# A change to a kernel

A Trainium2 kernel in raw Bass. Each change is traced through the code before it is run; then its result is given, and at the end why.

## The inputs

From the reference program:

~~~python
kernel_name = 'mk_dlrm_tower_d1_rec_r8_7016a3'
~~~

The reference program's inputs, by name, type and shape:

~~~text
dense_ctx: float32 [1024, 16]
ids: int32 [1024, 39]
tbl_0: float32 [1250, 16]
tbl_1: float32 [1000, 16]
tbl_2: float32 [12500, 16]
tbl_3: float32 [1250, 16]
tbl_4: float32 [125000, 16]
tbl_5: float32 [12500, 16]
tbl_6: float32 [1250, 16]
tbl_7: float32 [1250, 16]
tbl_8: float32 [1250, 16]
tbl_9: float32 [1250, 16]
tbl_10: float32 [1000, 16]
tbl_11: float32 [1250, 16]
tbl_12: float32 [1000, 16]
tbl_13: float32 [125000, 16]
tbl_14: float32 [1000, 16]
tbl_15: float32 [125000, 16]
tbl_16: float32 [1250, 16]
tbl_17: float32 [1250, 16]
tbl_18: float32 [12500, 16]
tbl_19: float32 [125000, 16]
tbl_20: float32 [12500, 16]
tbl_21: float32 [12500, 16]
tbl_22: float32 [1250, 16]
tbl_23: float32 [1000, 16]
tbl_24: float32 [1250, 16]
tbl_25: float32 [1000, 16]
tbl_26: float32 [1250, 16]
tbl_27: float32 [125000, 16]
tbl_28: float32 [12500, 16]
tbl_29: float32 [1000, 16]
tbl_30: float32 [1000, 16]
tbl_31: float32 [1000, 16]
tbl_32: float32 [12500, 16]
tbl_33: float32 [1250, 16]
tbl_34: float32 [1250, 16]
tbl_35: float32 [125000, 16]
tbl_36: float32 [125000, 16]
tbl_37: float32 [1250, 16]
tbl_38: float32 [1000, 16]
W_top1: float32 [272, 512]
b_top1: float32 [512]
W_top2: float32 [512, 256]
b_top2: float32 [256]
W_top3: float32 [256, 1]
L0_rec_w0: float32 [39, 39, 128]
L0_rec_w1: float32 [39, 64, 128]
L0_rec_w2: float32 [39, 64, 128]
L0_rec_b0: float32 [128]
L0_rec_b1: float32 [128]
L0_rec_b2: float32 [128]
~~~

## The kernel

This version passes the check below. Lines that stand in the diff are not repeated here, as marked.

~~~python
from contextlib import ExitStack
# ... lines 2 to 7 stand in the diff
AX_X = mybir.AxisListType.X
P = 128
FIELDS = 39
DIM = 16
# ... lines 12 to 22 stand in the diff
LAST_SLOTS = SAMPLES - (GROUPS - 1) * SLOTS
ROTATIONS = FIELDS // 2 + 1
C0 = -(-ROTATIONS // GROUPS)
# ... lines 26 to 45 stand in the diff
        def sb(name, shape, dt=F32):
            return ctx.enter_context(nc.sbuf_tensor(name, shape, dt))
        def sem(name):
            return ctx.enter_context(nc.semaphore(name))
        x0_dram = nc.dram_tensor("x0_rows", [TILES, 2 * FIELDS, TILE], F32, kind="Internal").ap()
        ids_sb = sb("ids_sb", [GP, TILES * SLOTS], I32)
        offsets_sb = sb("offsets_sb", [GP, SLOTS], I32)
        rows_sb = sb("rows_sb", [GP, SLOTS], I32)
        gathered = sb("gathered", [GP, SLOTS * DIM])
# ... lines 55 to 69 stand in the diff
        z = sb("z", [P, 2, BATCH])
        ctx_sb = sb("ctx_sb", [CTX, BATCH])
        wt1_sb = sb("wt1_sb", [P, 2, H1])
        wt1c_sb = sb("wt1c_sb", [CTX, H1])
        wt2_sb = sb("wt2_sb", [P, M1, H2])
# ... lines 75 to 102 stand in the diff
        direct1_ready = sem("direct1_ready")
        direct2_ready = sem("direct2_ready")
        sum01_done = sem("sum01_done")
        sum2_done = sem("sum2_done")
        h1_done = sem("h1_done")
        h1_ready = sem("h1_ready")
        h2_done = sem("h2_done")
        h2_ready = sem("h2_ready")
# ... lines 111 to 204 stand in the diff
        @block.vector
# ... lines 206 to 248 stand in the diff
                dve.wait_ge(direct0_ready, t + 1)
                dve.wait_ge(direct1_ready, t + 1)
                sum_dims(z[:, 0, bass.ds(t * SAMPLES, SAMPLES)], direct01[:, :]).then_inc(sum01_done, 1)
            def sum2(t):
                dve.wait_ge(direct2_ready, t + 2)
# ... lines 254 to 309 stand in the diff
            pe.wait_ge(sum2_done, TILES + 1)
            for n in range(NH):
                cols = slice(BANK * n, BANK * (n + 1))
                for m in range(M1):
                    outs = slice(P * m, P * (m + 1))
                    nc.tensor.matmul(ps[:, M1 * n + m, :], wt1_sb[:, 0, outs], z[:, 0, cols], start=True, stop=False)
                    nc.tensor.matmul(ps[:, M1 * n + m, :], wt1_sb[:, 1, outs], z[:, 1, cols], start=False, stop=False)
                    nc.tensor.matmul(ps[:, M1 * n + m, :], wt1c_sb[:, outs], ctx_sb[:, cols],
                                     start=False, stop=True).then_inc(h1_done, 1)
            for n in range(NH):
                for m in range(M2):
                    pe.wait_ge(h1_ready, M1 * (n + 1))
                    for c in range(M1):
                        mm = nc.tensor.matmul(ps[:, M1 * n + m, :], wt2_sb[:, c, P * m:P * (m + 1)],
                                              h1[:, c, BANK * n:BANK * (n + 1)], start=(c == 0), stop=(c == M1 - 1))
                    mm.then_inc(h2_done, 1)
            for n in range(NH):
                pe.wait_ge(h2_ready, M2 * (n + 1))
                for c in range(M2):
                    mm = nc.tensor.matmul(ps[0:1, n, :], wt3_sb[:, c:c + 1], h2[:, c, BANK * n:BANK * (n + 1)],
                                          start=(c == 0), stop=(c == M2 - 1))
                mm.then_inc(y_done, 1)
        @block.scalar
# ... lines 333 to 364 stand in the diff
                    act.wait_ge(h1_done, M1 * n + m + 1)
                    relu(h1[:, m, BANK * n:BANK * (n + 1)], ps[:, M1 * n + m, :], bt1_sb[:, m:m + 1]).then_inc(h1_ready, 1)
            for n in range(NH):
                for m in range(M2):
                    act.wait_ge(h2_done, M2 * n + m + 1)
                    relu(h2[:, m, BANK * n:BANK * (n + 1)], ps[:, M1 * n + m, :], bt2_sb[:, m:m + 1]).then_inc(h2_ready, 1)
def kernel(**inputs):
    import numpy as np
    import concourse.bacc as bacc
    from concourse.bass_utils import run_bass_kernel_spmd
    a = {k: np.asarray(v) for k, v in inputs.items()}
    tables = [a[f"tbl_{f}"] for f in range(FIELDS)]
    starts = np.cumsum([0] + [t.shape[0] for t in tables[:-1]]).astype(np.int32)
    sample = np.minimum(np.arange(GROUPS)[:, None] * SLOTS + np.arange(SLOTS)[None, :], SAMPLES - 1)
    ids = a["ids"].reshape(TILES, SAMPLES, FIELDS)[:, sample, :]
    ids = ids.transpose(1, 3, 0, 2).reshape(GP, TILES * SLOTS)
    offsets = np.broadcast_to(np.tile(starts, GROUPS)[:, None], (GP, SLOTS))
    i = np.arange(FIELDS)[None, :]
    k = (i + np.arange(ROTATIONS)[:, None]) % FIELDS
    w0 = a["L0_rec_w0"]
    host = {
        "table": np.concatenate(tables, axis=0),
        "ids": ids, "offsets": offsets,
        "ctx_t": a["dense_ctx"].T,
        "w0a": w0[i, k], "w0b": w0[k, i],
        "w1": a["L0_rec_w1"].reshape(FIELDS * HALF, SIZE),
        "w2": a["L0_rec_w2"].reshape(FIELDS * HALF, SIZE),
        "b0": a["L0_rec_b0"], "b1": a["L0_rec_b1"], "b2": a["L0_rec_b2"],
        "wt1": a["W_top1"], "bt1": a["b_top1"].reshape(M1, P).T,
        "wt2": a["W_top2"], "bt2": a["b_top2"].reshape(M2, P).T,
        "wt3": a["W_top3"].reshape(M2, P).T,
    }
    host = {k_: np.ascontiguousarray(v) for k_, v in host.items()}
    nc = bacc.Bacc("TRN2", target_bir_lowering=False, num_devices=1)
    args = [nc.dram_tensor(k_, v.shape, mybir.dt.from_np(v.dtype), kind="ExternalInput").ap() for k_, v in host.items()]
    args.append(nc.dram_tensor("out", (BATCH, 1), F32, kind="ExternalOutput").ap())
    tower(nc, *args)
    result = run_bass_kernel_spmd(nc, [host], core_ids=[0])
    return result.results[0]["out"]
~~~

## The check

Each version is built for the chip and then run in the instruction-level simulator with its race detector on. The run must end, and the outputs must be finite and agree with the reference within bounds. A version can fail by a data race, a semaphore race, a deadlock, NaN or inf, wrong values, a read of memory that it has not written, or a refusal by the build. The simulator fills memory that was never written with NaN and refuses most reads of bytes that still belong to an earlier tile. The race detector takes semaphore waits and drains, with what follows from them, as order. Queue order serves between TensorE's matmuls and transposes, except in the row-tile case below; on another engine it does not order a compute instruction's write after an earlier compute instruction's read, whatever the distance. It also counts as data races, when nothing orders them, two engines on one PSUM bank and 32-partition quadrant, reads included; two matmuls from different row tiles of one tiling mode into one bank and quadrant; and two Pool instructions in which different Q7 cores both read or both write the same 16 partitions, the cores being counted from each operand's start partition. A wait on an engine's compute instruction covers its earlier compute instructions. Most reads of SBUF or PSUM bytes last written under another tensor's name are refused, padding included.

## Change 1, to the kernel above

~~~diff
--- before.py
+++ after.py
@@ -2,6 +2,7 @@
 import concourse.bass as bass
 from concourse import mybir
 F32 = mybir.dt.float32
+F32R = mybir.dt.float32r
 I32 = mybir.dt.int32
 ALU = mybir.AluOpType
 ACT = mybir.ActivationFunctionType
@@ -12,11 +13,9 @@
 BATCH = 1024
 SIZE = 128
 HALF = SIZE // 2
-TILE = 1024
+TILE = 512
 SAMPLES = TILE // DIM
 TILES = BATCH // SAMPLES
-BANK = 512
-NB = TILE // BANK
 GROUPS = P // FIELDS
 GP = GROUPS * FIELDS
 SLOTS = -(-SAMPLES // GROUPS)
@@ -26,20 +25,32 @@
 C0_ROWS = [FIELDS * min(GROUPS, ROTATIONS - GROUPS * c) for c in range(C0)]
 C1 = -(-FIELDS // 2)
 C1_ROWS = [HALF * min(2, FIELDS - 2 * c) for c in range(C1)]
-PAIR = 2
-PAIRS0 = -(-C0 // PAIR)
-PAIRS1 = -(-C1 // PAIR)
-PAIRS_TILE = PAIRS0 + 2 * PAIRS1
-RING = 3
-SPREAD = 4
-SPREADS = -(-C1 // SPREAD)
-PREP = PAIRS0 + PAIRS1
-assert PAIRS_TILE % RING == 0
+UNIT = 4
+NATIVE, OWN, POOL = range(3)
+UNITS0 = [(OWN, 0, 4), (NATIVE, 4, C0)]
+UNITS1 = [(POOL, 0, 4), (NATIVE, 12, 16), (OWN, 4, 8), (POOL, 8, 12), (NATIVE, 16, C1)]
+SPLIT0 = 4
+SPLIT1 = 12
+TAKEN0 = [1, 0]
+TAKEN1 = [1, 0, 4, 2, 3]
+AHEAD = len(UNITS0) + len(UNITS1)
+TURN = len(UNITS0) + 2 * len(UNITS1)
+AT0, AT2, AT1 = AHEAD, AHEAD + len(UNITS0), AHEAD + len(UNITS0) + len(UNITS1)
+ORDER = UNITS0 + UNITS1 + UNITS0 + UNITS1 + UNITS1
+ORDER_END = UNITS0 + UNITS1 + UNITS1
+RING = 4
+POOL_RING = 2
+assert TURN % RING == 0
+def count(kind, n, t=0, order=ORDER):
+    return sum(u[0] == kind for u in order[:n]) + t * sum(u[0] == kind for u in ORDER[AHEAD:])
+def count_split(n, t=0, order=ORDER):
+    return count(OWN, n, t, order) + count(POOL, n, t, order)
 H1 = 512
 H2 = 256
 CTX = 16
 M1 = H1 // P
 M2 = H2 // P
+BANK = 512
 NH = BATCH // BANK
 def tower(nc, table, ids, offsets, ctx_t, w0a, w0b, w1, w2, b0, b1, b2, wt1, bt1, wt2, bt2, wt3, out):
     with ExitStack() as ctx:
@@ -55,15 +66,22 @@
         x0_rep = sb("x0_rep", [GP, TILE])
         x0_rot = sb("x0_rot", [GP, C0, TILE])
         x0_spread = sb("x0_spread", [P, C1, TILE])
-        prod = sb("prod", [P, RING, PAIR, TILE])
-        x1 = sb("x1", [P, TILE])
-        x2 = sb("x2", [P, TILE])
+        prod = sb("prod", [P, RING, UNIT, TILE])
+        own_hi = sb("own_hi", [P, UNIT, TILE], F32R)
+        own_lo = sb("own_lo", [P, UNIT, TILE], F32R)
+        pool_hi = sb("pool_hi", [P, POOL_RING, UNIT, TILE], F32R)
+        pool_lo = sb("pool_lo", [P, POOL_RING, UNIT, TILE], F32R)
         direct01 = sb("direct01", [P, TILE])
         direct2 = sb("direct2", [P, TILE])
         w0_sb = sb("w0_sb", [GP, C0, SIZE])
-        w0b_sb = sb("w0b_sb", [GP, C0, SIZE])
-        w1_sb = sb("w1_sb", [P, C1, SIZE])
-        w2_sb = sb("w2_sb", [P, C1, SIZE])
+        w1_sb = sb("w1_sb", [P, C1 - SPLIT1, SIZE])
+        w2_sb = sb("w2_sb", [P, C1 - SPLIT1, SIZE])
+        w0_hi = sb("w0_hi", [GP, SPLIT0, SIZE], F32R)
+        w0_lo = sb("w0_lo", [GP, SPLIT0, SIZE], F32R)
+        w1_hi = sb("w1_hi", [P, SPLIT1, SIZE], F32R)
+        w1_lo = sb("w1_lo", [P, SPLIT1, SIZE], F32R)
+        w2_hi = sb("w2_hi", [P, SPLIT1, SIZE], F32R)
+        w2_lo = sb("w2_lo", [P, SPLIT1, SIZE], F32R)
         b0_sb = sb("b0_sb", [P, 1])
         b1_sb = sb("b1_sb", [P, 1])
         b2_sb = sb("b2_sb", [P, 1])
@@ -75,28 +93,43 @@
         wt3_sb = sb("wt3_sb", [P, M2])
         bt1_sb = sb("bt1_sb", [P, M1])
         bt2_sb = sb("bt2_sb", [P, M2])
-        h1 = x0_spread[:, 0:M1, :]
-        h2 = x0_spread[:, M1:M1 + M2, :]
-        y = x0_spread[0:1, M1 + M2, :]
+        def staged(slot, rows, chunks):
+            return prod[0:rows, slot, :, :].rearrange("p u n -> p (u n)")[:, 0:chunks * SIZE].rearrange(
+                "p (c s) -> p c s", s=SIZE)
+        w1_staged, w2_staged, w0b_staged = staged(0, P, SPLIT1), staged(1, P, SPLIT1), staged(2, GP, C0)
+        spread_flat = x0_spread[:, :, :].rearrange("p c n -> p (c n)")
+        h1 = spread_flat[:, 0:M1 * BATCH].rearrange("p (m n) -> p m n", m=M1)
+        h2 = spread_flat[:, M1 * BATCH:(M1 + M2) * BATCH].rearrange("p (m n) -> p m n", m=M2)
+        y = spread_flat[0:1, (M1 + M2) * BATCH:(M1 + M2 + 1) * BATCH]
         ps = ctx.enter_context(nc.psum_tensor("ps", [P, 8, BANK], F32))
-        ps0, ps1, ps2 = (ps[:, NB * i:NB * i + NB, :] for i in range(3))
+        ps0, ps1, ps2 = (ps[:, i, :] for i in range(3))
+        rep_ps = ps[0:GP, 3, :]
+        x1 = ps[:, 4, :]
+        x2 = ps[:, 5, :]
         ids_loaded = sem("ids_loaded")
         rows_ready = sem("rows_ready")
         rows_seen = sem("rows_seen")
         tile_gathered = sem("tile_gathered")
         x0_written = sem("x0_written")
         rep_loaded = sem("rep_loaded")
+        rep_ready = sem("rep_ready")
         rot_loaded = sem("rot_loaded")
-        spread_loaded = [sem(f"spread_loaded{i}") for i in range(SPREADS)]
-        w0_zeroed = sem("w0_zeroed")
+        spread_loaded = [sem(f"spread_loaded{i}") for i in range(len(UNITS1))]
         w0_loaded = sem("w0_loaded")
+        w0b_loaded = sem("w0b_loaded")
+        w0b_zeroed = sem("w0b_zeroed")
         w0_ready = sem("w0_ready")
         w1_loaded = sem("w1_loaded")
         w2_loaded = sem("w2_loaded")
+        whi_ready = sem("whi_ready")
+        wlo_ready = sem("wlo_ready")
         biases_loaded = sem("biases_loaded")
         top_loaded = sem("top_loaded")
         prod_ready = sem("prod_ready")
-        prod_used = sem("prod_used")
+        hi_ready = sem("hi_ready")
+        own_lo_ready = sem("own_lo_ready")
+        pool_lo_ready = sem("pool_lo_ready")
+        used = {NATIVE: sem("native_used"), OWN: sem("own_used"), POOL: sem("pool_used")}
         x1_ready = sem("x1_ready")
         x2_ready = sem("x2_ready")
         direct0_ready = sem("direct0_ready")
@@ -111,94 +144,121 @@
         y_done = sem("y_done")
         y_ready = sem("y_ready")
         out_written = sem("out_written")
-        def end0(tile):
-            return PREP + (tile - 1) * PAIRS_TILE + PAIRS0
-        def end1(tile):
-            return PREP + tile * PAIRS_TILE
-        def end2(tile):
-            return end0(tile + 1) + PAIRS1
         block = ctx.enter_context(nc.Block())
         @block.gpsimd
         def _(pool):
-            pool.wait_ge(ids_loaded, 32)
-            def gather_tile(t):
+            def low_parts(n, t, order=ORDER):
+                nth = count(POOL, n, 0, order)
+                c = order[n][2] - order[n][1]
+                pool.wait_ge(hi_ready, count_split(n + 1, t, order))
+                nc.gpsimd.tensor_tensor(pool_lo[:, nth % POOL_RING, 0:c, :], prod[:, n % RING, 0:c, :],
+                                        pool_hi[:, nth % POOL_RING, 0:c, :].bitcast(F32), ALU.subtract
+                                        ).then_inc(pool_lo_ready, 1)
+            def look_up(t):
                 nc.gpsimd.tensor_tensor(rows_sb[:], ids_sb[:, bass.ds(t * SLOTS, SLOTS)], offsets_sb[:],
                                         ALU.add).then_inc(rows_ready, 1)
                 pool.wait_ge(rows_ready, t + 1)
                 pool.sem_inc(rows_seen, 1)
-                for j in range(SLOTS):
+            def gather(first, end):
+                for j in range(first, end):
                     nc.gpsimd.indirect_dma_start(
                         gathered[:, DIM * j:DIM * (j + 1)], None, table[:, :],
                         bass.IndirectOffsetOnAxis(ap=rows_sb[:, j:j + 1], axis=0),
                     ).then_inc(tile_gathered, 16)
-                pool.wait_ge(tile_gathered, 16 * SLOTS * (t + 1))
-                for r in range(GROUPS):
-                    n = DIM * (SLOTS if r < GROUPS - 1 else LAST_SLOTS)
-                    src = gathered[FIELDS * r:FIELDS * (r + 1), 0:n]
-                    for twice in range(2):
-                        dst = bass.AP(tensor=x0_dram.tensor,
-                                      offset=t * (2 * FIELDS * TILE) + (twice * FIELDS * TILE + r * SLOTS * DIM),
-                                      ap=[[TILE, FIELDS], [1, n]])
-                        pool.dma_start(dst, src).then_inc(x0_written, 16)
-                pool.wait_ge(x0_written, 16 * 2 * GROUPS * (t + 1))
-            with pool.Fori(0, TILES) as t:
-                gather_tile(t)
+            pool.wait_ge(ids_loaded, 32)
+            look_up(0)
+            gather(0, SLOTS)
+            pool.wait_ge(x0_written, 16 * 2 * GROUPS)
+            look_up(1)
+            gather(0, SLOTS)
+            low_parts(2, 0)
+            low_parts(5, 0)
+            with pool.Fori(0, TILES - 2) as t:
+                low_parts(AT2, t)
+                pool.wait_ge(x0_written, 16 * 2 * GROUPS * (t + 2))
+                look_up(t + 2)
+                gather(0, 4)
+                low_parts(AT2 + 3, t)
+                gather(4, 8)
+                low_parts(AT1, t)
+                gather(8, SLOTS)
+                low_parts(AT1 + 3, t)
+            low_parts(AT2, TILES - 2)
+            low_parts(AT2 + 3, TILES - 2)
+            low_parts(AT1, TILES - 2)
+            low_parts(AT1 + 3, TILES - 2)
+            low_parts(AHEAD, TILES - 1, ORDER_END)
+            low_parts(AHEAD + 3, TILES - 1, ORDER_END)
         @block.sync
         def _(sp):
+            def group(g):
+                return slice(FIELDS * g, FIELDS * (g + 1)), -(-(ROTATIONS - g) // GROUPS)
             sp.dma_start(ids_sb[:], ids).then_inc(ids_loaded, 16)
             sp.dma_start(offsets_sb[:], offsets).then_inc(ids_loaded, 16)
             for g in range(GROUPS):
-                n = -(-(ROTATIONS - g) // GROUPS)
-                rows = slice(FIELDS * g, FIELDS * (g + 1))
+                rows, n = group(g)
                 sp.dma_start(w0_sb[rows, 0:n, :], w0a[g::GROUPS].rearrange("c i s -> i c s")).then_inc(w0_loaded, 16)
-            sp.wait_ge(w0_zeroed, 1)
+            sp.wait_ge(w0b_zeroed, 1)
             for g in range(GROUPS):
-                n = -(-(ROTATIONS - g) // GROUPS)
-                rows = slice(FIELDS * g, FIELDS * (g + 1))
+                rows, n = group(g)
                 first = 1 if g == 0 else 0
-                sp.dma_start(w0b_sb[rows, first:n, :],
-                             w0b[g + GROUPS * first::GROUPS].rearrange("c i s -> i c s")).then_inc(w0_loaded, 16)
+                sp.dma_start(w0b_staged[rows, first:n, :],
+                             w0b[g + GROUPS * first::GROUPS].rearrange("c i s -> i c s")).then_inc(w0b_loaded, 16)
+            for w, w_staged, w_sb, loaded in ((w1, w1_staged, w1_sb, w1_loaded), (w2, w2_staged, w2_sb, w2_loaded)):
+                whole = w[0:(C1 - 1) * P, :].rearrange("(c p) s -> p c s", p=P)
+                sp.dma_start(w_staged, whole[:, 0:SPLIT1, :]).then_inc(loaded, 16)
+                sp.dma_start(w_sb[:, 0:C1 - 1 - SPLIT1, :], whole[:, SPLIT1:, :]).then_inc(loaded, 16)
+                sp.dma_start(w_sb[0:HALF, C1 - 1 - SPLIT1, :], w[(C1 - 1) * P:, :]).then_inc(loaded, 16)
+            for b, b_sb in ((b0, b0_sb), (b1, b1_sb), (b2, b2_sb)):
+                sp.dma_start(b_sb[:], b.rearrange("(s a) -> s a", a=1)).then_inc(biases_loaded, 16)
             def x0_rows(t, first, pattern):
-                return bass.AP(tensor=x0_dram.tensor, offset=t * (2 * FIELDS * TILE) + first * TILE, ap=pattern)
+                return bass.AP(tensor=x0_dram.tensor, offset=t * (2 * FIELDS * TILE) + first, ap=pattern)
+            def write_x0(t):
+                sp.wait_ge(tile_gathered, 16 * SLOTS * (t + 1))
+                for r in range(GROUPS):
+                    n = DIM * (SLOTS if r < GROUPS - 1 else LAST_SLOTS)
+                    for twice in range(2):
+                        sp.dma_start(x0_rows(t, twice * FIELDS * TILE + r * SLOTS * DIM, [[TILE, FIELDS], [1, n]]),
+                                     gathered[FIELDS * r:FIELDS * (r + 1), 0:n]).then_inc(x0_written, 16)
             def load_rotations(t):
                 sp.wait_ge(x0_written, 16 * 2 * GROUPS * (t + 1))
                 for g in range(GROUPS):
-                    rows = slice(FIELDS * g, FIELDS * (g + 1))
-                    n = -(-(ROTATIONS - g) // GROUPS)
+                    rows, _ = group(g)
                     sp.dma_start(x0_rep[rows, :], x0_rows(t, 0, [[TILE, FIELDS], [1, TILE]])).then_inc(rep_loaded, 16)
+                for g in range(GROUPS):
+                    rows, n = group(g)
                     sp.dma_start(x0_rot[rows, 0:n, :],
-                                 x0_rows(t, g, [[TILE, FIELDS], [GROUPS * TILE, n], [1, TILE]])).then_inc(rot_loaded, 16)
+                                 x0_rows(t, g * TILE, [[TILE, FIELDS], [GROUPS * TILE, n], [1, TILE]])
+                                 ).then_inc(rot_loaded, 16)
             def load_spread(t, i):
-                c = SPREAD * i
+                _, c, end = UNITS1[i]
                 for g in range(2):
-                    n = min(SPREAD, (FIELDS - g + 1) // 2 - c)
+                    n = min(end, (FIELDS - g + 1) // 2) - c
                     sp.dma_start(x0_spread[HALF * g:HALF * (g + 1), c:c + n, :],
-                                 x0_rows(t, 2 * c + g, [[0, HALF], [2 * TILE, n], [1, TILE]])
+                                 x0_rows(t, (2 * c + g) * TILE, [[0, HALF], [2 * TILE, n], [1, TILE]])
                                  ).then_inc(spread_loaded[i], 16)
+            def load_tile(t):
+                sp.wait_ge(rep_ready, t + 1)
+                sp.wait_ge(prod_ready, t * TURN + (AT1 - TURN))
+                load_rotations(t + 1)
+                for i in range(len(UNITS1)):
+                    sp.wait_ge(prod_ready, t * TURN + (AT2 + i + 1))
+                    load_spread(t + 1, i)
+            write_x0(0)
             load_rotations(0)
-            for i in range(SPREADS):
+            for i in range(len(UNITS1)):
                 load_spread(0, i)
-                if i == 0:
-                    sp.dma_start(w1_sb[:, 0:C1 - 1, :],
-                                 w1[0:(C1 - 1) * P, :].rearrange("(c p) s -> p c s", p=P)).then_inc(w1_loaded, 16)
-                    sp.dma_start(w1_sb[0:HALF, C1 - 1, :], w1[(C1 - 1) * P:, :]).then_inc(w1_loaded, 16)
-                    for b, b_sb in ((b0, b0_sb), (b1, b1_sb), (b2, b2_sb)):
-                        sp.dma_start(b_sb[:], b.rearrange("(s a) -> s a", a=1)).then_inc(biases_loaded, 16)
-            sp.dma_start(w2_sb[:, 0:C1 - 1, :],
-                         w2[0:(C1 - 1) * P, :].rearrange("(c p) s -> p c s", p=P)).then_inc(w2_loaded, 16)
-            sp.dma_start(w2_sb[0:HALF, C1 - 1, :], w2[(C1 - 1) * P:, :]).then_inc(w2_loaded, 16)
+            write_x0(1)
             for dst, src in ((ctx_sb[:], ctx_t),
                              (wt1_sb[:], wt1[0:2 * P, :].rearrange("(c p) n -> p c n", p=P)),
                              (wt1c_sb[:], wt1[2 * P:, :]),
                              (wt2_sb[:], wt2.rearrange("(c p) n -> p c n", p=P)),
                              (wt3_sb[:], wt3), (bt1_sb[:], bt1), (bt2_sb[:], bt2)):
                 sp.dma_start(dst, src).then_inc(top_loaded, 16)
-            with sp.Fori(0, TILES - 1) as t:
-                sp.wait_ge(prod_ready, end1(t) - PAIRS1)
-                load_rotations(t + 1)
-                for i in range(SPREADS):
-                    sp.wait_ge(prod_ready, end0(t + 1) + min(SPREAD // PAIR * (i + 1), PAIRS1))
-                    load_spread(t + 1, i)
+            with sp.Fori(0, TILES - 2) as t:
+                load_tile(t)
+                write_x0(t + 2)
+            load_tile(TILES - 2)
             sp.wait_ge(y_ready, NH)
             sp.dma_start(out.rearrange("b a -> a b"), y).then_inc(out_written, 16)
             sp.wait_ge(out_written, 16)
@@ -206,43 +266,54 @@
         def _(dve):
             dve.sem_inc(sum01_done, 1)
             dve.sem_inc(sum2_done, 1)
-            nc.vector.memset(w0b_sb[:, 0, :], 0.0).then_inc(w0_zeroed, 1)
-            dve.wait_ge(w0_loaded, 16 * 2 * GROUPS)
-            nc.vector.tensor_tensor(w0_sb[:, 0:C0 - 1, :], w0_sb[:, 0:C0 - 1, :], w0b_sb[:, 0:C0 - 1, :],
+            nc.vector.memset(w0b_staged[:, 0, :], 0.0).then_inc(w0b_zeroed, 1)
+            dve.wait_ge(w0_loaded, 16 * GROUPS)
+            dve.wait_ge(w0b_loaded, 16 * GROUPS)
+            nc.vector.tensor_tensor(w0_sb[:, 0:C0 - 1, :], w0_sb[:, 0:C0 - 1, :], w0b_staged[:, 0:C0 - 1, :],
                                     ALU.add).then_inc(w0_ready, 1)
             rows = C0_ROWS[C0 - 1]
-            nc.vector.tensor_tensor(w0_sb[0:rows, C0 - 1, :], w0_sb[0:rows, C0 - 1, :], w0b_sb[0:rows, C0 - 1, :],
+            nc.vector.tensor_tensor(w0_sb[0:rows, C0 - 1, :], w0_sb[0:rows, C0 - 1, :], w0b_staged[0:rows, C0 - 1, :],
                                     ALU.add).then_inc(w0_ready, 1)
-            def runs(chunk_rows, pair):
-                cs = list(range(PAIR * pair, min(PAIR * pair + PAIR, len(chunk_rows))))
-                if len({chunk_rows[c] for c in cs}) == 1:
-                    return [(0, cs[0], len(cs), chunk_rows[cs[0]])]
-                return [(k, c, 1, chunk_rows[c]) for k, c in enumerate(cs)]
-            def products(slot, pair, chunk_rows, left, right):
-                for k, c, n, rows in runs(chunk_rows, pair):
-                    last = nc.vector.tensor_tensor(prod[0:rows, slot, k:k + n, :], left(rows, c, n),
-                                                   right(rows, c, n), ALU.mult)
+            for i, (w, w_hi, w_lo) in enumerate(((w0_sb[:, 0:SPLIT0, :], w0_hi, w0_lo), (w1_staged, w1_hi, w1_lo),
+                                                 (w2_staged, w2_hi, w2_lo))):
+                dve.wait_ge(whi_ready, i + 1)
+                nc.vector.tensor_tensor(w_lo[:], w, w_hi[:].bitcast(F32), ALU.subtract).then_inc(wlo_ready, 1)
+            def products(n, t, order, chunk_rows, left, right):
+                if n >= RING:
+                    kind = order[n - RING][0]
+                    free = {NATIVE: used[NATIVE], OWN: own_lo_ready, POOL: pool_lo_ready}[kind]
+                    dve.wait_ge(free, count(kind, n - RING + 1, t, order))
+                _, first, end = order[n]
+                full = sum(chunk_rows[c] == chunk_rows[0] for c in range(first, end))
+                for c, m in ((first, full), (first + full, end - first - full)):
+                    if m:
+                        rows = chunk_rows[c]
+                        last = nc.vector.tensor_tensor(prod[0:rows, n % RING, c - first:c - first + m, :],
+                                                       left(rows, c, m), right(rows, c, m), ALU.mult)
                 last.then_inc(prod_ready, 1)
+            def low_parts(n, t, order, rows):
+                c = order[n][2] - order[n][1]
+                dve.wait_ge(hi_ready, count_split(n + 1, t, order))
+                nc.vector.tensor_tensor(own_lo[0:rows, 0:c, :], prod[0:rows, n % RING, 0:c, :],
+                                        own_hi[0:rows, 0:c, :].bitcast(F32), ALU.subtract).then_inc(own_lo_ready, 1)
             def same(x):
-                return lambda rows, c, n: x[0:rows, :].unsqueeze(1).to_broadcast([rows, n, TILE])
+                return lambda rows, c, m: x[0:rows, :].unsqueeze(1).to_broadcast([rows, m, TILE])
             def chunks_of(x):
-                return lambda rows, c, n: x[0:rows, c:c + n, :]
-            def layer0(t, at, count):
-                dve.wait_ge(rep_loaded, 16 * GROUPS * (t + 1))
-                dve.wait_ge(rot_loaded, 16 * GROUPS * (t + 1))
-                for q in range(PAIRS0):
-                    if at + q >= RING:
-                        dve.wait_ge(prod_used, count + (q + 1 - RING))
-                    products((at + q) % RING, q, C0_ROWS, same(x0_rep), chunks_of(x0_rot))
-            def layer12(t, at, count, x, after):
-                for q in range(PAIRS1):
-                    if x is x1 and PAIR * q % SPREAD == 0:
-                        dve.wait_ge(spread_loaded[PAIR * q // SPREAD], 32 * (t + 1))
-                    if at + q >= RING:
-                        dve.wait_ge(prod_used, count + (q + 1 - RING))
-                    products((at + q) % RING, q, C1_ROWS, chunks_of(x0_spread), same(x))
-                    if q == 1:
-                        after()
+                return lambda rows, c, m: x[0:rows, c:c + m, :]
+            def layer0(n, t, tile, order=ORDER):
+                dve.wait_ge(rep_ready, tile + 1)
+                dve.wait_ge(rot_loaded, 16 * GROUPS * (tile + 1))
+                for i in range(len(UNITS0)):
+                    products(n + i, t, order, C0_ROWS, chunks_of(x0_rot), same(rep_ps))
+                low_parts(n, t, order, GP)
+            def layer12(n, t, tile, x, sums, sums_after, order=ORDER):
+                for i in range(len(UNITS1)):
+                    if x is x1:
+                        dve.wait_ge(spread_loaded[i], 32 * (tile + 1))
+                    products(n + i, t, order, C1_ROWS, chunks_of(x0_spread), same(x))
+                    if i == sums_after:
+                        sums(t)
+                low_parts(n + 2, t, order, P)
             def sum_dims(z_out, src):
                 return nc.vector.tensor_reduce(z_out, src.rearrange("p (b d) -> p b d", d=DIM), AX_X, ALU.add)
             def sum01(t):
@@ -254,56 +325,69 @@
                 sum_dims(z[:, 1, bass.ds(t * SAMPLES, SAMPLES)], direct2[:, :]).then_inc(sum2_done, 1)
             layer0(0, 0, 0)
             dve.wait_ge(x1_ready, 2)
-            layer12(0, PAIRS0, PAIRS0, x1, lambda: None)
+            layer12(len(UNITS0), 0, 0, x1, None, None)
             with dve.Fori(0, TILES - 1) as t:
-                at = PREP
-                layer0(t + 1, at, t * PAIRS_TILE + at)
+                layer0(AT0, t, t + 1)
                 dve.wait_ge(x2_ready, 2 * (t + 1))
-                at += PAIRS0
-                layer12(t, at, t * PAIRS_TILE + at, x2, lambda: sum01(t))
+                layer12(AT2, t, t, x2, sum01, 1)
                 dve.wait_ge(x1_ready, 2 * (t + 2))
-                at += PAIRS1
-                layer12(t + 1, at, t * PAIRS_TILE + at, x1, lambda: sum2(t))
+                layer12(AT1, t, t + 1, x1, sum2, 3)
             last = TILES - 1
             dve.wait_ge(x2_ready, 2 * TILES)
-            layer12(last, PREP + last * PAIRS_TILE, PREP + last * PAIRS_TILE, x2, lambda: sum01(last))
+            layer12(AHEAD, last, last, x2, sum01, 1, ORDER_END)
             sum2(last)
             for n in range(NH):
                 dve.wait_ge(y_done, n + 1)
                 nc.vector.tensor_copy(y[:, BANK * n:BANK * (n + 1)], ps[0:1, n, :]).then_inc(y_ready, 1)
         @block.tensor
         def _(pe):
-            def layer(at, count, chunk_rows, w, out_ps):
-                for q in range(-(-len(chunk_rows) // PAIR)):
-                    pe.wait_ge(prod_ready, count + (q + 1))
-                    for k in range(PAIR):
-                        c = PAIR * q + k
-                        if c >= len(chunk_rows):
-                            continue
-                        rows = chunk_rows[c]
-                        for n in range(NB):
-                            mm = nc.tensor.matmul(out_ps[:, n, :], w[0:rows, c, :],
-                                                  prod[0:rows, (at + q) % RING, k, BANK * n:BANK * (n + 1)],
-                                                  start=(c == 0), stop=(c == len(chunk_rows) - 1))
-                    mm.then_inc(prod_used, 1)
+            def layer(n, t, chunk_rows, taken, native_w, native_first, w_hi, w_lo, out_ps, order=ORDER):
+                begun = False
+                for i in taken:
+                    kind, first, end = order[n + i]
+                    if kind == NATIVE:
+                        pe.wait_ge(prod_ready, n + i + 1 + t * TURN)
+                    elif kind == OWN:
+                        pe.wait_ge(own_lo_ready, count(OWN, n + i + 1, t, order))
+                    else:
+                        pe.wait_ge(pool_lo_ready, count(POOL, n + i + 1, t, order))
+                    nth = count(POOL, n + i, 0, order) % POOL_RING
+                    for c in range(first, end):
+                        rows = slice(0, chunk_rows[c])
+                        stop = i == taken[-1] and c == end - 1
+                        if kind == NATIVE:
+                            mm = nc.tensor.matmul(out_ps, native_w[rows, c - native_first, :],
+                                                  prod[rows, (n + i) % RING, c - first, :],
+                                                  start=not begun, stop=stop)
+                        else:
+                            hi, lo = ((own_hi[rows, c - first, :], own_lo[rows, c - first, :]) if kind == OWN else
+                                      (pool_hi[rows, nth, c - first, :], pool_lo[rows, nth, c - first, :]))
+                            nc.tensor.matmul(out_ps, w_hi[rows, c, :], lo, start=not begun, stop=False)
+                            nc.tensor.matmul(out_ps, w_lo[rows, c, :], hi, start=False, stop=False)
+                            mm = nc.tensor.matmul(out_ps, w_hi[rows, c, :], hi, start=False, stop=stop)
+                        begun = True
+                    mm.then_inc(used[kind], 1)
+            def layer0(n, t):
+                layer(n, t, C0_ROWS, TAKEN0, w0_sb, 0, w0_hi, w0_lo, ps0)
+            def layer1(n, t):
+                layer(n, t, C1_ROWS, TAKEN1, w1_sb, SPLIT1, w1_hi, w1_lo, ps1)
+            def layer2(n, t, order=ORDER):
+                layer(n, t, C1_ROWS, TAKEN1, w2_sb, SPLIT1, w2_hi, w2_lo, ps2, order)
             pe.wait_ge(w0_ready, 2)
-            layer(0, 0, C0_ROWS, w0_sb, ps0)
-            pe.wait_ge(w1_loaded, 32)
-            layer(PAIRS0, PAIRS0, C1_ROWS, w1_sb, ps1)
-            pe.wait_ge(w2_loaded, 32)
+            pe.wait_ge(wlo_ready, 3)
+            layer0(0, 0)
+            pe.wait_ge(w1_loaded, 48)
+            layer1(len(UNITS0), 0)
+            pe.wait_ge(w2_loaded, 48)
             with pe.Fori(0, TILES - 1) as t:
-                at = PREP
                 pe.wait_ge(direct0_ready, t + 1)
-                layer(at, t * PAIRS_TILE + at, C0_ROWS, w0_sb, ps0)
-                at += PAIRS0
+                layer0(AT0, t)
                 pe.wait_ge(direct2_ready, t + 1)
-                layer(at, t * PAIRS_TILE + at, C1_ROWS, w2_sb, ps2)
-                at += PAIRS1
+                layer2(AT2, t)
                 pe.wait_ge(direct1_ready, t + 1)
-                layer(at, t * PAIRS_TILE + at, C1_ROWS, w1_sb, ps1)
+                layer1(AT1, t)
             pe.wait_ge(direct2_ready, TILES)
-            at = PREP + (TILES - 1) * PAIRS_TILE
-            layer(at, at, C1_ROWS, w2_sb, ps2)
+            layer2(AHEAD, TILES - 1, ORDER_END)
             pe.wait_ge(top_loaded, 16 * 7)
             pe.wait_ge(direct2_ready, TILES + 1)
             pe.wait_ge(sum01_done, TILES + 1)
@@ -333,32 +417,66 @@
         def _(act):
             def relu(dst, src, bias):
                 return nc.scalar.activation(dst, src, ACT.Relu, bias=bias)
-            def flat(out_ps, rows):
-                return out_ps[rows, :, :].rearrange("p n c -> p (n c)")
+            def copy(dst, src):
+                return nc.scalar.activation(dst, src, ACT.Copy)
             LOW, HIGH = slice(0, HALF), slice(HALF, SIZE)
-            def split_outputs(t, end, out_ps, bias, x, x_ready, direct, direct_ready):
-                act.wait_ge(prod_used, end)
+            def high_parts(n, t, order=ORDER, rows=P):
+                kind, first, end = order[n]
+                act.wait_ge(prod_ready, n + 1 + t * TURN)
+                ring = 1 if kind == OWN else POOL_RING
+                if count(kind, n, 0, order) >= ring:
+                    act.wait_ge(used[kind], count(kind, n + 1, t, order) - ring)
+                hi = own_hi if kind == OWN else pool_hi[:, count(POOL, n, 0, order) % POOL_RING, :, :]
+                copy(hi[0:rows, 0:end - first, :], prod[0:rows, n % RING, 0:end - first, :]).then_inc(hi_ready, 1)
+            def copy_rep(tile):
+                act.wait_ge(rep_loaded, 16 * GROUPS * (tile + 1))
+                copy(rep_ps, x0_rep[:, :]).then_inc(rep_ready, 1)
+            def split_outputs(tile, out_ps, bias, x, x_ready, direct, direct_ready):
                 for half in (LOW, HIGH):
-                    relu(x[half, :], flat(out_ps, LOW), bias[LOW, :]).then_inc(x_ready, 1)
-                act.wait_ge(sum01_done, t + 1)
-                relu(direct, flat(out_ps, HIGH), bias[HIGH, :]).then_inc(direct_ready, 1)
-            def outputs0(t, end):
-                split_outputs(t, end, ps0, b0_sb, x1, x1_ready, direct01[LOW, :], direct0_ready)
-            def outputs1(t):
-                split_outputs(t, end1(t), ps1, b1_sb, x2, x2_ready, direct01[HIGH, :], direct1_ready)
-            def outputs2(t, end):
-                act.wait_ge(prod_used, end)
+                    relu(x[half, :], out_ps[LOW, :], bias[LOW, :]).then_inc(x_ready, 1)
+                act.wait_ge(sum01_done, tile + 1)
+                relu(direct, out_ps[HIGH, :], bias[HIGH, :]).then_inc(direct_ready, 1)
+            def outputs0(n, t, tile):
+                act.wait_ge(used[OWN], count(OWN, n + len(UNITS0), t))
+                split_outputs(tile, ps0, b0_sb, x1, x1_ready, direct01[LOW, :], direct0_ready)
+            def outputs1(n, t, tile):
+                act.wait_ge(used[POOL], count(POOL, n + len(UNITS1), t))
+                split_outputs(tile, ps1, b1_sb, x2, x2_ready, direct01[HIGH, :], direct1_ready)
+            def outputs2(n, t, order=ORDER):
+                act.wait_ge(used[POOL], count(POOL, n + len(UNITS1), t, order))
                 act.wait_ge(sum2_done, t + 1)
-                relu(direct2[:, :], flat(ps2, slice(0, P)), b2_sb[:, :]).then_inc(direct2_ready, 1)
+                relu(direct2[:, :], ps2, b2_sb[:, :]).then_inc(direct2_ready, 1)
             act.sem_inc(direct2_ready, 1)
+            act.wait_ge(w0_ready, 1)
+            copy(w0_hi[:], w0_sb[:, 0:SPLIT0, :]).then_inc(whi_ready, 1)
+            act.wait_ge(w1_loaded, 48)
+            copy(w1_hi[:], w1_staged).then_inc(whi_ready, 1)
+            act.wait_ge(w2_loaded, 48)
+            copy(w2_hi[:], w2_staged).then_inc(whi_ready, 1)
             act.wait_ge(biases_loaded, 16 * 3)
-            outputs0(0, PAIRS0)
-            outputs1(0)
+            n1 = len(UNITS0)
+            copy_rep(0)
+            high_parts(0, 0, rows=GP)
+            outputs0(0, 0, 0)
+            for i in (0, 2, 3):
+                high_parts(n1 + i, 0)
             with act.Fori(0, TILES - 1) as t:
-                outputs0(t + 1, end0(t + 1))
-                outputs2(t, end2(t))
-                outputs1(t + 1)
-            outputs2(TILES - 1, end1(TILES - 1) + PAIRS1)
+                copy_rep(t + 1)
+                high_parts(AT0, t, rows=GP)
+                outputs1(AT1 - TURN, t, t)
+                high_parts(AT2, t)
+                outputs0(AT0, t, t + 1)
+                high_parts(AT2 + 2, t)
+                high_parts(AT2 + 3, t)
+                high_parts(AT1, t)
+                outputs2(AT2, t)
+                high_parts(AT1 + 2, t)
+                high_parts(AT1 + 3, t)
+            last = TILES - 1
+            outputs1(AT1 - TURN, last, last)
+            for i in (0, 2, 3):
+                high_parts(AHEAD + i, last, ORDER_END)
+            outputs2(AHEAD, last, ORDER_END)
             act.wait_ge(top_loaded, 16 * 7)
             for n in range(NH):
                 for m in range(M1):
~~~

### Trace

1. The diff in order.
   - Constants: `TILE = 512`, `BANK` moved, units of kinds NATIVE/OWN/POOL, `RING = 4`, counting helpers.
   - Buffers: `prod` becomes [P,4,4,512]. F32R `own_hi/lo`, `pool_hi/lo` and `w*_hi/lo` are added. `w0b_sb`, `x1`, `x2` leave SBUF.
   - Views: `w1_staged`, `w2_staged`, `w0b_staged` lie in `prod` slots 0, 1, 2; `h1`, `h2`, `y` lie in flattened `x0_spread`.
   - PSUM: banks 0-2 `ps0..2`, 3 `rep_ps`, 4 `x1`, 5 `x2`.
   - Semaphores: `prod_used` is split into `used[...]`; `hi_ready`, `own_lo_ready`, `pool_lo_ready`, `whi_ready`, `wlo_ready`, `rep_ready`, `w0b_*` are new.
   - Pool: gathers plus low parts. SP: x0 writes, loads. DVE: weight low parts, products, own low parts. PE: one native or three split matmuls per chunk. ACT: high parts, rep copy, outputs.

2. Numbers. SAMPLES 32, TILES 32, GROUPS 3, GP 117, SLOTS 11, LAST_SLOTS 10, C0 7 (last chunk 78 rows), C1 20 (last 64 rows). AHEAD 7, TURN 12, AT0 7, AT2 9, AT1 14. The order is 0 O, 1 N | 2 P, 3 N, 4 O, 5 P, 6 N | 7 O, 8 N | 9 P, 10 N, 11 O, 12 P, 13 N | 14 P, 15 N, 16 O, 17 P, 18 N. Each turn adds 3 OWN, 4 POOL and 5 NATIVE.

3. Does SBUF hold it? In bytes:
   - Ids, offsets, rows and gathered: 2200.
   - `x0_rep` 2048, `x0_rot` 14336, `x0_spread` 40960, `prod` 32768: running 92312.
   - Own pair 16384, pool pair 32768: 141464. Direct pair 4096: 145560.
   - Native weights 3584+4096+4096: 157336. Split weights 4096+24576: 186008.
   - `z` 8192, ctx 4096, `wt1` 4096, `wt1c` 2048, `wt2` 4096: 208536. Small vectors with padding are about 200.
   
   The total is near 208736. The Trainium skill's SBUF page gives about 208 KiB usable, 212992 bytes. About 4.2 KB remains, so it fits.

4. Are the views inside their parents? A `prod` slot holds 2048 floats; 12*128 = 1536 and 7*128 = 896 fit. `h1`+`h2`+`y` need 7168 of 10240 floats. Closed.

5. Operand legality. `same(rep_ps)` and `same(x1)` give VectorE one PSUM input beside an SBUF one, which the skill's PSUM page permits. ACT writes fp32 to PSUM. Pool's low parts read only `prod` and `pool_hi`, both SBUF. Each accumulating output is one bank, 512 fp32. The hi and lo operands are produced as F32R by ACT, DVE or Pool. Nothing printed is illegal.

6. Does ring reuse count correctly? At n=7, t=0, `order[3]` is N and the wait is `used[NATIVE]` >= 2; PE's TAKEN1 issues natives 1 then 4, so the second native increment is unit 3. At t=1 the wait is 7, and ORDER[:16] holds natives 1, 3, 6, 8, 10, 13, 15: seven. At n=11, `order[7]` is O and `own_lo_ready` >= 3+3t, incremented by `low_parts(7)` earlier in DVE's queue. At n=13, `pool_lo_ready` covers unit 9. At the tail n=7, t=31, ORDER_END still has N at index 3. These close through the counts.

7. Deadlock? In iteration t ACT runs rep, high 7, outputs1(t), high 9, outputs0(t+1), high 11, 12, 14, outputs2(t), high 16, 17. Product 9 needs `x2_ready` from outputs1, issued before high 9. outputs0's direct half needs sum01(t), issued after product 10, which needs only earlier units. sum2(t) follows product 17 and needs outputs2(t), which precedes high 16 and 17; product 17 itself needs native 13, taken by PE's layer2. Pool waits `x0_written` for tile t+1, which SP issued in the previous trip; SP's `write_x0(t+2)` waits on gathers that need low parts only up to unit 14. No cycle appears.

8. Are PSUM bank accesses ordered? `copy_rep(t+1)` waits for `rep_loaded`, issued after `prod_ready` >= 12t+2, so DVE's bank 3 reads have ended. Writing `x1` for t+1 waits on `used[OWN]` >= 3+3t, which implies unit 7's low part, later in DVE's queue than the old `x1` reads. `x2` is covered likewise by POOL unit 17. PE reuses ps0, ps1, ps2 after direct0/1/2 increments that follow ACT's reads. Closed.

9. Who orders the staged weights against the first products? DVE reads `w1_staged` (slot 0) and `w2_staged` (slot 1) in `nc.vector.tensor_tensor(w_lo[:], w, w_hi[:].bitcast(F32), ALU.subtract).then_inc(wlo_ready, 1)`. Next `layer0(0, 0, 0)` waits for `rep_ready` >= 1 and `rot_loaded` >= 48, then `products` with n=0 writes `prod[0:117, 0, 0:4, :]` and n=1 writes slot 1. The test `if n >= RING` is false for n=0 and n=1, so no ring wait is issued.

10. Does either wait imply that the DVE subtracts ended? `rep_ready` is incremented by ACT's `copy_rep(0)`, whose earlier waits are `w0_ready` >= 1, `w1_loaded`, `w2_loaded`, `biases_loaded` and `rep_loaded`; none is `wlo_ready`. `rep_loaded` and `rot_loaded` come from SP, which waited on `w0b_zeroed`, `tile_gathered` and `x0_written`; none reaches a subtract. `whi_ready` >= 3 covers only ACT's reads. The only waiter on `wlo_ready` is `pe.wait_ge(wlo_ready, 3)`, and PE feeds back to DVE first through `x1_ready`, after units 0 and 1 are written.

11. Does DVE's queue supply the order? The check says that outside TensorE queue order does not order a compute instruction's write after an earlier compute instruction's read, whatever the distance. The skill's VectorE page describes a flush between ops as a start-to-start gap and not as a visibility fence. The finding is an unordered write after read on `prod` slot 0 (n=0 against the `w1_staged` read) and slot 1 (n=1 against the `w2_staged` read).

12. Slot 2: `w0b_staged` is read by the two adds, and product n=2 comes after `x1_ready` >= 2, which passes through PE's `w0_ready` >= 2. That slot is ordered. RAW on `w0_sb` in the first subtract is ordered by `whi_ready` >= 1, since ACT waited for `w0_ready` >= 1.

13. Other same-engine reuse: DVE's OWN slots wait on `own_lo_ready`; `own_hi`, `own_lo` and the pool pairs are gated through ACT's `used` wait; `rows_sb` and `gathered` on Pool are gated by `x0_written`. Only the staging hand-over lacks such a wait.

14. Weighing. Ring counts, banks, space and progress all close. The missing order in steps 9 to 11 exists on every schedule, in the prologue, before any output. The values would likely be right, but the forecast is that the race detector reports the first products' write into `prod` against the staged weight read.

Verdict before the run: it fails with a data race (chance of passing: 13 in 100).

### Result

The version failed with a data race.

~~~text
RaceCondition: Single-core race (core 0)
WRITE(prod) without proper synchronization with prior op READ(prod) which is DVE instruction #5, but this WRITE is only synchronized with DVE instructions through #2.
Prior Instruction I-459 : DVE TensorTensor wait:S[whi_ready]>=2 out=[dt.float32r@w1_lo_set:[[1536, 128], [1, 1536]]] in=[dt.float32@prod_set:[[8192, 128], [1, 1536]], dt.float32@w1_hi_set:[[1536, 128], [1, 1536]]] op=AluOpType.subtract  update:S[wlo_ready]++1
Current Instruction I-464 : DVE TensorTensor wait:S[rot_loaded]>=48 out=[dt.float32@prod_set:[[8192, 117], [1, 2048]]] in=[dt.float32@x0_rot_set:[[3584, 117], [1, 2048]], dt.float32@ps_set+1536:[[4096, 117], [0, 4], [1, 512]]] op=AluOpType.mult  update:S[prod_ready]++1
~~~

## Trying a fix

Steps 9 to 11 found this fault. DVE instruction #5 is I-459, the subtract reading `w1_staged`; I-464 is product n=0 on `prod` slot 0, synchronized only through #2. The repair must supply completion of all three subtracts before `layer0(0, 0, 0)`; slot 1 has the same gap.

~~~diff
--- before.py
+++ after.py
@@ -324,4 +324,5 @@
                 dve.wait_ge(direct2_ready, t + 2)
                 sum_dims(z[:, 1, bass.ds(t * SAMPLES, SAMPLES)], direct2[:, :]).then_inc(sum2_done, 1)
+            dve.wait_ge(wlo_ready, 3)
             layer0(0, 0, 0)
             dve.wait_ge(x1_ready, 2)
~~~

The third increment of `wlo_ready` covers every earlier DVE read of slots 0, 1 and 2, so the first products follow them. All three increments come from subtracts already ahead in DVE's queue, fed by weight loads and ACT copies that need no product, so no cycle arises. No count or space changes. The remaining risk is a fault deeper in the loops that this early race hid; the recounted ring and bank waits make it the smaller chance. Chance of passing: 86 in 100.

The patched version passed the check.

The run confirms that the wait removes the reported race and that no fault in the loops lay hidden behind it; the patched version was not run on a chip. The patch cures the fault. It orders slightly more than the race needs: the first subtract does not read `prod`, product n=0 needs only the second subtract and product n=1 only the third, so the statement before the run that all three must be complete before `layer0(0, 0, 0)` asked too much. The same wait directly after the loop of weight subtracts would precede the same products.

## Why change 1 failed

The deciding rule is the check's: outside TensorE, queue order does not order a compute instruction's write after an earlier compute instruction's read. Before change 1, `prod` held only products and the weights lay in tensors of their own, so the first products had no staged read to follow. Whether a chip would be harmed is not settled: the runs shown are the simulator's.

The trace in hindsight. The forecast before the first run was right. Steps 9 to 11 decided it, and they hold: the same pair of accesses, the false ring guard and the absence of a path from the subtracts to `rep_ready` or `rot_loaded`. Step 10's list of ACT waits explains the last synchronized instruction: of them only `w0_ready` >= 1 leads back to DVE past the memset, since the weight loads follow SP's wait on `w0b_zeroed`. The patched version passes with one added wait on `wlo_ready`, so the doubts on SBUF space, operand legality, ring counts, PSUM banks and progress in steps 3 to 8 are settled for the check. Step 11's slot 1 pair was not reported separately; the same wait orders it.

To carry over. When a ring buffer is also used to stage data before the loop, check that each first write, which the ring guard exempts, is ordered after the completion of the staged reads of its slot, by a wait or an explicit drain, or by what follows from earlier waits as for slot 2, even when reader and writer are on one engine other than TensorE.
